# A change to a kernel

A Trainium2 kernel in raw Bass. Each change is traced through the code before it is run; then its result is given, and at the end why.

## The inputs

From the reference program:

~~~python
kernel_name = 'mk_seq_postln_d1_jaxref_r8_3904c6'
_drawn_inputs = setup_inputs
def setup_inputs(seed: int=0):
    np.random.seed(seed)
    _w = jnp.asarray
    def _L0_attn_setup():
        import jax, jax.numpy as jnp
        import numpy as np
        D_MODEL, N_HEADS, BATCH, SEQ = (128, 16, 2, 256)
        def get_freqs(seq, n_dim):
            inv_freq = 1.0 / 10000.0 ** (jnp.arange(0, n_dim, 2, dtype=jnp.float32) / n_dim)
            pos = jnp.arange(seq, dtype=jnp.float32)
            return pos[:, None] * inv_freq[None, :]
        def rope(x, freq):
            cos = jnp.cos(freq)[None, :, None, :]
            sin = jnp.sin(freq)[None, :, None, :]
            x1, x2 = (x[..., ::2], x[..., 1::2])
            r1 = x1 * cos - x2 * sin
            r2 = x1 * sin + x2 * cos
            return jnp.stack([r1, r2], axis=-1).reshape(x.shape)
        key = jax.random.key(seed)
        ks = jax.random.split(key, 5)
        w_scale = 0.01
        return {'x': jax.random.normal(ks[0], (BATCH, SEQ, D_MODEL), dtype=jnp.float32), 'qw': jax.random.normal(ks[1], (D_MODEL, D_MODEL), dtype=jnp.float32) * w_scale, 'kw': jax.random.normal(ks[2], (D_MODEL, D_MODEL), dtype=jnp.float32) * w_scale, 'vw': jax.random.normal(ks[3], (D_MODEL, D_MODEL), dtype=jnp.float32) * w_scale, 'ow': jax.random.normal(ks[4], (D_MODEL, D_MODEL), dtype=jnp.float32) * w_scale}
    _L0_attn_in = _L0_attn_setup()
    def _L0_ffn_setup():
        import jax, jax.numpy as jnp
        import numpy as np
        B, S, D, F, E, K = (4, 256, 128, 512, 4, 2)
        key = jax.random.key(seed)
        k = jax.random.split(key, 6)
        x = jax.random.normal(k[0], (B, S, D), jnp.float32)
        router_w = jax.random.normal(k[1], (D, E), jnp.float32) * D ** (-0.5)
        router_b = jnp.zeros((E,), jnp.float32)
        w1 = jax.random.normal(k[2], (E, D, F), jnp.float32) * 0.02
        w3 = jax.random.normal(k[3], (E, D, F), jnp.float32) * 0.02
        w2 = jax.random.normal(k[4], (E, F, D), jnp.float32) * 0.02
        return {'x': x, 'router_w': router_w, 'router_b': router_b, 'w1': w1, 'w3': w3, 'w2': w2}
    _L0_ffn_in = _L0_ffn_setup()
    _d = {'L0_attn_x': _L0_attn_in['x'], 'L0_attn_qw': _L0_attn_in['qw'], 'L0_attn_kw': _L0_attn_in['kw'], 'L0_attn_vw': _L0_attn_in['vw'], 'L0_attn_ow': _L0_attn_in['ow'], 'L0_ffn_router_w': _L0_ffn_in['router_w'], 'L0_ffn_router_b': _L0_ffn_in['router_b'], 'L0_ffn_w1': _L0_ffn_in['w1'], 'L0_ffn_w3': _L0_ffn_in['w3'], 'L0_ffn_w2': _L0_ffn_in['w2']}
    _x0 = _d['L0_attn_x']
    _d['L0_attn_x'] = jax.random.normal(jax.random.fold_in(jax.random.key(seed), 1), (2, 1024, 128), dtype=_x0.dtype)
    del _x0
    return _d
def setup_inputs(seed=0):
    import zlib
    import numpy as np
    out = dict(_drawn_inputs(seed))
    spreads = {'L0_ffn_router_b': (0.0, 0.8)}
    factors = {'L0_attn_qw': 8.0,
     'L0_attn_kw': 8.0,
     'L0_attn_vw': 8.0,
     'L0_attn_ow': 8.0,
     'L0_ffn_router_w': 8.0,
     'L0_ffn_w1': 6.408,
     'L0_ffn_w3': 6.392,
     'L0_ffn_w2': 6.372}
    for name, (base, spread) in spreads.items():
        noise = np.random.default_rng([zlib.crc32(name.encode()), seed]).standard_normal(out[name].shape)
        drawn = base * np.exp(spread * noise) if base else spread * noise
        out[name] = jnp.asarray(drawn.astype(out[name].dtype))
    for name, factor in factors.items():
        out[name] = (out[name] * factor).astype(out[name].dtype)
    return out
~~~

## The kernel

This version passes the check below. Parts that the changes do not touch are left out, as marked.

~~~python
from contextlib import ExitStack
import numpy as np
import concourse.bass as bass
from concourse import mybir
F32 = mybir.dt.float32
F32R = mybir.dt.float32r
BF16 = mybir.dt.bfloat16
ALU = mybir.AluOpType
ACT = mybir.ActivationFunctionType
AX = mybir.AxisListType
P = 128
B, S, D = 2, 1024, 128
H = 16
DH = D // H
E, F = 4, 512
T = B * S
EPS = 1e-5
GH = 4
QD = P // GH
NG = H // GH
GROUPS = B * NG
CH = 512
NC = S // CH
CHUNKS = T // CH
TI = CH // P
NPR = 2
HR = P // NPR
# ... lines 28 to 38 left out
FT = F // P
UNITS = E * FT
# ... lines 41 to 49 left out
T_UNITS = [(c, kt, h) for c, kt in T_TILES for h in range(GH // t_heads(c, kt))]
T_END = [sum(u[:2] in T_TILES[:t + 1] for u in T_UNITS) for t in range(len(T_TILES))]
NS = len(S_UNITS)
NT = len(T_UNITS)
# ... lines 54 to 60 left out
C_STEPS = 16
C_AT = [2 + 16 * r // 14 for r in range(C_STEPS)]
PROJ_FIRST = 4
# ... lines 64 to 73 left out
E_LAST = 3
WARM = (CH - QB, CH - QB, P)
RES_FROM = 2
def stage_plan(with_s, with_t):
# ... lines 78 to 104 left out
    for x, ((c, kt, h), ahead) in enumerate(t_units):
        at = T_UNITS.index((c, kt, h)) + NT * ahead
        plan.append(("T", c, kt, h, ahead))
        if not with_s and at in C_AT:
# ... lines 109 to 130 left out
def steady_plan(order, done=0):
    s_units, small = iter(S_UNITS), iter([("MROWS", NC - 1), ("MROWS", 0)])
    t_units = iter([(*u, 0) for u in T_UNITS[T_END[done]:]] + [(*u, 1) for u in T_UNITS[:T_END[0]]])
    tiles, use, plan = iter(T_TILES[done + 1 if done else 0:]), iter(range(len(order))), []
    for letter in order:
        if letter == "s":
            plan.append(("S", *next(s_units)))
        if letter == "t":
            plan.append(("T", *next(t_units)))
# ... lines 140 to 146 left out
    return plan + [("END",)]
PROLOGUE = stage_plan(True, False)
STEADY = steady_plan(STEADY_ORDER)
assert [sum(x[0] == k for x in STEADY) for k in ("S", "T", "PV", "MROWS")] == [NS, NT, NPV, 2]
FIRST = steady_plan(FIRST_ORDER, done=TI - 1)
LAST = stage_plan(False, True)
STAGES = [PROLOGUE, FIRST] + [STEADY] * (GROUPS - 2) + [LAST]
JOBS = [(s, step) for s, plan in enumerate(STAGES) for step in plan if step[0] in ("S", "MROWS")]
JOB = {x: i for i, x in enumerate(JOBS)}
NJOBS = len(JOBS)
LAST_JOBS = sum(s < GROUPS for s, _ in JOBS)
def last_score(s, c):
    return JOB[s, ("S", *S_UNITS[sum(SEG_S[:c + 1]) - 1])]
PIECE = 3 * E * F // (GROUPS - 2)
# ... lines 161 to 176 stand in the diff
    ctx = ExitStack()
    with ctx:
        def sb(name, shape, dt=F32):
            return ctx.enter_context(nc.sbuf_tensor(name, shape, dt))
        def sem(name):
            return ctx.enter_context(nc.semaphore(name))
# ... lines 183 to 189 left out
        def halves(ch, e):
            parts = 2 if (ch, e) == (CHUNKS - 1, E - 1) else 1
            return [slice(k * CH // parts, (k + 1) * CH // parts) for k in range(parts)]
        def ring(s, step):
            return small_bank if s == GROUPS else job_bank[JOB[s, step] % SB]
        q_dram = nc.dram_tensor("q_scratch", (B * H * DH, PRODUCTS, S), BF16).ap()
# ... lines 196 to 201 stand in the diff
        tri = sb("tri", [P, 2, E * E])
        wqk = sb("wqk", [P, 4, D])
        wv, wo = sb("wv", [P, D]), sb("wo", [P, D])
        rw, rb = sb("rw", [P, E]), sb("rb", [P, E])
        xT = sb("xT", [P, T])
        x_res = sb("x_res", [P, T // P, D])
        w_raw = sb("w_raw", [P, PIECE])
        w_hi, w_lo = sb("w_hi", [P, 3 * E * F], F32R), sb("w_lo", [P, 3 * E * F], F32R)
        by_sb = sb("by_sb", [P, 2, 2, CH])
        by_cos, by_sin = by_sb[:, 0, :, :], by_sb[:, 1, :, :]
        roped = sb("roped", [P, 2, CH])
        q_flat = [sb(f"q_op{u}", [P, NPR * S], F32R) for u in range(2)]
        q_op = [flat[:, :].bitcast(BF16).rearrange("p (c k i q) -> p c k i q", c=NC, i=2, q=QB) for flat in q_flat]
        k_flat = [sb(f"k_op{u}", [P, NPR * S // 2], F32R) for u in range(2)]
        k_op = [flat[:, :].bitcast(BF16).rearrange("p (r t) -> p r t", r=NPR) for flat in k_flat]
        v_op = [sb(f"v_op{u}", [P, KT, GH, QD]) for u in range(2)]
        num = sb("num", [P, PB, GH, CH])
        early = num[:, 0:PB - 1, :, :].rearrange("p i h t -> p (i h t)").bitcast(BF16)\
            .rearrange("p (n r t) -> p n r t", n=2 * CHUNKS, r=PARTS)
# ... lines 221 to 224 left out
        def rope_part(n, r):
            if n < 2 * NC:
# ... lines 227 to 229 left out
            return late_turn[n - PROJ_FIRST][1].bitcast(BF16)[:, r * CH:(r + 1) * CH]
        maxima = sb("maxima", [P, 2, NPR, S // QB])
        neg_max, rest = sb("neg_max", [P, NPR, NB]), sb("rest", [P, NPR, NB])
# ... lines 233 to 239 stand in the diff
        x1_hi = [q_flat[0][:, ch * CH:(ch + 1) * CH] for ch in range(CHUNKS)]
        x1_lo = [k_flat[ch // 2][:, ch % 2 * CH:(ch % 2 + 1) * CH] for ch in range(CHUNKS)]
        stats, y_stats = (sb(n, [P, TI, 6]) for n in ("stats", "y_stats"))
        mv, y_mv = (sb(n, [P, TI, 2]) for n in ("mv", "y_mv"))
        veps, rstd, y_veps, y_rstd = (sb(n, [P, TI]) for n in ("veps", "rstd", "y_veps", "y_rstd"))
        minus_half = sb("minus_half", [P, TI])
        logits = sb("logits", [P, TI, E])
        gt, ge = sb("gt", [P, TI, E, E]), sb("ge", [P, TI, E, E])
        rank, chosen = sb("rank", [P, TI, E]), sb("chosen", [P, TI, E])
        top, gate_w, second = sb("top", [P, TI]), sb("gate_w", [P, TI, E]), sb("second", [P, TI])
        gates, gates_t = sb("gates", [P, E, TI]), sb("gates_t", [E * TI, P])
        hid_hi, hid_lo = q_flat[1][:, :].rearrange("p (n t) -> p n t", n=HB), sb("hid_lo", [P, HB, CH], F32R)
# ... lines 252 to 255 left out
        ld_v, ld_res, ld_small = (sem(n) for n in ("ld_v", "ld_res", "ld_small"))
        ld_proj = [sem(f"ld_proj_{x}") for x in "qk"]
        ld_tab = [sem(f"ld_tab{c}") for c in range(NC)]
        ld_x = [sem(f"ld_x{ch}") for ch in range(CHUNKS)]
        ld_w = sem("ld_w")
        zeros_stored = sem("zeros_stored")
        ops_filled = sem("ops_filled")
        q_loaded = [[sem(f"q_loaded{u}{c}") for c in range(NC)] for u in range(2)]
        k_loaded = [[sem(f"k_loaded{u}{c}") for c in range(NC)] for u in range(2)]
        v_laid = [sem(f"v_laid{u}") for u in range(2)]
        rot_ready, proj_ready, turned, roped_ready, rest_ready = (sem(n) for n in (
            "rot_ready", "proj_ready", "turned", "roped_ready", "rest_ready"))
        part_ready = [sem(f"part_ready{r}") for r in range(PARTS)]
        late_turned, late_step, late_ready = sem("late_turned"), sem("late_step"), sem("late_ready")
        parts_stored = [[sem(f"parts_stored{i}{x}") for x in "qk"] for i in range(CHUNKS)]
        v_proj, v_cleared, v_copied = (sem(n) for n in ("v_proj", "v_cleared", "v_copied"))
        job_ready, job_read = sem("job_ready"), sem("job_read")
# ... lines 273 to 278 stand in the diff
        w_split, w_hi_done, causal_cleared = sem("w_split"), sem("w_hi_done"), sem("causal_cleared")
        c_mg, c_mgs, c_y, c_var, c_rstd, c_x1, c_x1t, c_hi, c_log, c_lo, c_tanh, c_top = (
            sem(n) for n in ("c_mg", "c_mgs", "c_y", "c_var", "c_rstd", "c_x1", "c_x1t",
                             "c_hi", "c_log", "c_lo", "c_tanh", "c_top"))
        g_turned, g_copied, g_stored = sem("g_turned"), sem("g_copied"), sem("g_stored")
        g_loaded = [[sem(f"g_loaded{i}{e}") for e in range(E)] for i in range(2)]
        c_done, c_x1s = sem("c_done"), sem("c_x1s")
        f_ab, f_silu, f_hid, f_hi, f_lo, f_eo, f_tr, f_y = (sem(n) for n in (
            "f_ab", "f_silu", "f_hid", "f_hi", "f_lo", "f_eo", "f_tr", "f_y"))
        f_w2 = sem("f_w2")
        c_step, f_step = sem("c_step"), sem("f_step")
        f_var, f_rstd, f_z = sem("f_var"), sem("f_rstd"), sem("f_z")
        out_stored = sem("out_stored")
# ... lines 292 to 295 left out
        def load_q(eng, n, u, c):
            for h in range(GH):
                pr, i = divmod(h, 2)
                at = (n * GH + h) * DH
                eng.dma_start(q_op[u][i * HR:i * HR + KROWS, c, pr * NB:(pr + 1) * NB, i, :],
                              q_dram[at:at + DH, :, c * CH:(c + 1) * CH].rearrange("d r t -> (d r) t"))\
# ... lines 302 to 305 left out
        def load_k(eng, n, u, c):
            cols = slice(c * CH, (c + 1) * CH)
            by_pair = k_dram[n * GH * DH:(n + 1) * GH * DH, :, cols].rearrange("(p i d) r t -> i (d r) p t", p=NPR, i=2)
# ... lines 309 to 312 left out
        def _(sp):
            sp.dma_start(wqk[:, 0, :], qw).then_inc(ld_proj[0], 16)
            sp.dma_start(xT[0:P // 2, 0:CH], x_feat[0:P // 2, 0:CH]).then_inc(ld_x[0], 16)
            for ch in range(1, CHUNKS):
                sp.dma_start(xT[:, ch * CH:(ch + 1) * CH], x_feat[:, ch * CH:(ch + 1) * CH]).then_inc(ld_x[ch], 16)
# ... lines 318 to 322 left out
            for dst, src in ((ident[:, :], ident_d), (causal[:, CH - QB:CH], mask_d)):
                sp.dma_start(dst, src).then_inc(ld_small, 16)
# ... lines 325 to 347 left out
            for n in range(2, 2 * NC):
# ... lines 349 to 367 left out
            for dst, src in ((wo[:, :], ow), (rw[:, :], router_w),
                             (tri[:, :, :], tri_d), (rb[:, :], router_b.partition_broadcast(P))):
                sp.dma_start(dst, src).then_inc(ld_small, 16)
            def gather_heads(n):
# ... lines 372 to 381 stand in the diff
                for step in plan:
                    if step[0] == "MROWS":
                        send_rows(s, step, u if step[1] == 0 else v)
# ... lines 385 to 390 stand in the diff
                        if s + 1 == NG:
                            for ch in range(NC, CHUNKS):
# ... lines 393 to 395 left out
                        if s == 2:
                            for block_n in range(PROJ_FIRST, 2 * CHUNKS):
                                store(block_n)
                    if step == ("T", 1, TI, 0, 0):
                        sp.wait_ge(t_ready, NT * n + T_END[2 * TI - 1])
                        load_k(sp, s + 1, v, 0)
                        sp.wait_ge(w_split, 1 + n)
# ... lines 403 to 408 stand in the diff
                        load_k(sp, s + 1, v, 1)
            def spread_gates(ch):
# ... lines 411 to 413 left out
                for e in range(E):
                    sp.dma_start(gate_rows[ch % 2][:, e, :], g_dram[ch, e, :].partition_broadcast(P))\
# ... lines 416 to 421 stand in the diff
                sp.dma_start(out[ch * CH:ch * CH + tiles * P, :].rearrange("(t p) d -> p t d", p=P), z_sb[:, 0:tiles, :])\
                    .then_inc(out_stored, 16)
            for s in range(1, GROUPS + 1):
                stage(STAGES[s], s, s % 2, load=s < GROUPS - 1)
            for ch in range(0, CHUNKS):
# ... lines 427 to 430 left out
            store_out(CHUNKS - 1)
            sp.wait_ge(out_stored, 16 * (CHUNKS + 1) + 16)
        @block.gpsimd
        def _(pool):
# ... lines 435 to 442 left out
            def late_block(k):
                n, r = PROJ_FIRST + k // LATE_STEPS, k % LATE_STEPS
                at = n - PROJ_FIRST
                cols = slice(n // 2 % NC * CH, (n // 2 % NC + 1) * CH)
                by_cos, by_sin = late_turn[at]
                if r == 0:
                    pool.wait_ge(late_turned, at + 1)
                    ins = pool.tensor_tensor(by_cos, by_cos, cos_sb[:, cols], ALU.mult)
# ... lines 451 to 471 left out
            def lay_v(g, b, u):
                pool.tensor_copy(v_op[u][:, :, :, 0:DH],
                                 v_tok[:, bass.ds(b * KT, KT), bass.ds(g * GH * DH, GH * DH)]
                                 .rearrange("p k (h d) -> p k h d", h=GH)).then_inc(v_laid[u], 1)
# ... lines 476 to 492 left out
            def stage(plan, n, u, split=False):
                done = 0
                for step in plan:
# ... lines 496 to 511 left out
                    if kt >= TI * c and h + 1 == GH // t_heads(c, kt):
# ... lines 513 to 516 left out
                        pool.affine_select(out=tile, in_=tile, compare_op=ALU.is_ge, fill=0.0, base=0,
                                           pattern=[[0, GH], [1, P]], channel_multiplier=-1)\
                            .then_inc(masked, 1)
                    if split and step == ("T", 1, 0, 1, 0):
# ... lines 521 to 526 left out
            pool.wait_ge(v_copied, NC)
            lay_v(0, 0, 0)
            stage(PROLOGUE, -1, 0)
            for n in range(GROUPS - 1):
                stage(STAGES[n + 1], n, 1 - n % 2, split=n > 0)
            def between(ch, r, first=False):
                if r == 3:
                    pool.wait_ge(c_var, ch + 1)
                    pool.tensor_tensor(rstd[:, :], veps[:, :], minus_half[:, :], ALU.pow).then_inc(c_rstd, 1)
            def experts(ch, n):
                if 1 <= n <= UNITS and not (ch == CHUNKS - 1 and n == UNITS):
# ... lines 538 to 542 left out
                if n == RSTD_STEP:
                    pool.wait_ge(f_var, ch + 1)
                    pool.tensor_tensor(y_rstd[:, :], y_veps[:, :], minus_half[:, :], ALU.pow).then_inc(f_rstd, 1)
            pool.wait_ge(ops_filled, 5)
# ... lines 547 to 560 stand in the diff
        @block.scalar
        def _(act):
            act.dma_start(wqk[:, 2, :], kw).then_inc(ld_proj[1], 16)
            act.dma_start(xT[P // 2:P, 0:CH], x_feat[P // 2:P, 0:CH]).then_inc(ld_x[0], 16)
# ... lines 565 to 583 left out
            def copy_turns(n):
                act.wait_ge(proj_ready, n + 1)
                pair, at = 3 + 2 * (n % 2), n - PROJ_FIRST
                act.activation(late_turn[at][0], bank[pair][:, :], ACT.Copy)
                act.activation(late_turn[at][1], bank[pair + 1][:, :], ACT.Copy).then_inc(late_turned, 1)
# ... lines 589 to 606 left out
            for ch in range(NC):
# ... lines 608 to 610 left out
            def stage(plan, n, split=False):
                scale = float(DH) ** -0.5
                for step in plan:
                    if split and step == ("T", 1, 0, 0, 0):
# ... lines 615 to 617 left out
                    if step[0] == "T":
# ... lines 619 to 629 left out
                                       ACT.Exp, scale=scale).then_inc(t_exped, 1)
                    if step[0] == "OCOPY":
                        _, c, ahead = step
# ... lines 633 to 639 stand in the diff
                            if ch == 0:
                                for stored in parts_stored[NC]:
                                    act.wait_ge(stored, PARTS * 16)
# ... lines 643 to 645 left out
                    if step[0] == "C" and step[1] == 12:
                        between(0, 0, 0, step[1])
                    if step[0] == "E":
                        experts_hi(0, step[1])
                        experts_silu(0, step[1])
            for n in range(-1, GROUPS - 1):
                stage(STAGES[n + 1], n, split=n > 0)
            def between(ch, b, c, r):
                turns = bank[7]
                if r == 7:
                    act.wait_ge(c_x1t, 1 + ch + 1)
                    act.activation(x1_hi[ch], turns[:, :], ACT.Copy).then_inc(c_hi, 1)
                if r == 8:
                    act.wait_ge(c_log, 1 + ch)
                    act.wait_ge(c_lo, 1 + ch + 1)
                    act.wait_ge(f_y, (ch - 1) * E + 1)
                    act.activation(x1_tw[:, :], turns[:, :], ACT.Copy).then_inc(c_x1s, 1)
                if r == 12:
                    act.wait_ge(c_top, 1 + ch + 1)
                    act.wait_ge(c_done, ch * 2 + 1)
                    act.activation(gate_w[:, :, :], logits[:, :, :], ACT.Tanh).then_inc(c_tanh, 1)
            def experts_hi(ch, n):
                if 1 <= n <= UNITS:
                    m = n - 1
                    act.wait_ge(f_hid, ch * UNITS + m + 1 + 2)
                    act.wait_ge(f_w2, ch * UNITS + m + 1)
                    act.activation(hid_hi[:, m % HB, :], hid[:, m % HB, :], ACT.Copy).then_inc(f_hi, 1)
            def experts_silu(ch, n):
                if n < UNITS:
                    act.wait_ge(f_ab, ch * UNITS + n + 1)
                    act.wait_ge(f_hid, ch * UNITS + n + 1)
# ... lines 677 to 695 stand in the diff
                for n in range(HEAD, HEAD + UNITS):
                    both(n, i)
            for n in range(HEAD, Z_STEP + 1):
                experts_hi(CHUNKS - 1, n)
                experts_silu(CHUNKS - 1, n)
            act.wait_ge(f_z, 1 + CHUNKS + 1)
            act.dma_start(out[T - CH // 2:T, :].rearrange("(t p) d -> p t d", p=P), z_sb[:, TI // 2:TI, :])\
                .then_inc(out_stored, 16)
        @block.vector
        def _(dve):
# ... lines 706 to 708 left out
            steps = [0]
            def step_done(ins, looped=None):
                steps[0] += 1
                ins.then_inc(dve_step, 1)
                dve.wait_ge(dve_step, steps[0])
# ... lines 714 to 720 left out
            for u in range(2):
                dve.memset(v_op[u][:, :, :, DH:2 * DH], 1.0).then_inc(v_cleared, 1)
# ... lines 723 to 726 left out
            def turns_of(n):
# ... lines 728 to 735 left out
                dve.tensor_tensor(by_cos[:, n % 2, :], bank[pair][:, :], cos_sb[:, cols], ALU.mult)
                dve.tensor_tensor(by_sin[:, n % 2, :], bank[pair + 1][:, :], sin_sb[:, cols], ALU.mult)\
# ... lines 738 to 757 left out
            sum_of_turns(2)
            turns_of(3)
            first_rest(2)
# ... lines 761 to 768 stand in the diff
                        width = s_width(j, half)
                        if s > 0 and c not in seen:
                            seen.add(c)
                            dve.wait_ge(max_split, NC * (s - 1) + c + 1)
                        job = JOB[s, step]
                        dve.wait_ge(job_ready, job + 1)
                        for i, pr in enumerate(prs):
                            at = slice(i * width, (i + 1) * width)
                            if half == c:
                                if j == 0 and i == 0 and plan is PROLOGUE:
                                    dve.wait_ge(ld_small, 16 * 2)
                                ins = dve.tensor_tensor_reduce(
                                    masked_s[job % SB][:, at], ring(s, step)[:, at], causal[:, CH - width:CH],
                                    1.0, LOWEST, ALU.add, ALU.max, maxima[:, half, pr, j:j + 1])
                            else:
                                ins = dve.tensor_reduce(maxima[:, half, pr, j:j + 1], ring(s, step)[:, at],
# ... lines 785 to 794 left out
                        dve.tensor_copy(max_rows[c][:, :], ring(s, step)[0:NPR * PARTS * NB, 0:P]).then_inc(job_read, 1)
                    if step[0] == "C":
# ... lines 797 to 802 stand in the diff
                for i in range(TI):
                    dve.bn_stats(stats[:, i, :], src(i)).then_inc(step_sem, 1)
# ... lines 805 to 810 left out
            def normalise(src, dst, done_sem, mv, rstd, tiles=range(TI)):
                for i in tiles:
                    ins = dve.tensor_scalar(dst(i), src(i), mv[:, i, 0:1], rstd[:, i:i + 1], ALU.subtract, ALU.mult)
                ins.then_inc(done_sem, 1)
            def between(ch, r, first=False):
# ... lines 816 to 819 left out
                    dve.wait_ge(c_step, ch * C_CHAIN + k)
                k = 1 + 2 * TI
# ... lines 822 to 832 stand in the diff
                                           x_res[:, bass.ds(ch * TI, TI), :].rearrange("p i d -> p (i d)"), ALU.add), 1)
                if r == 2:
# ... lines 835 to 848 left out
                a = logits[:, :, :].unsqueeze(2).broadcast_to([P, TI, E, E])
                z = logits[:, :, :].unsqueeze(3).broadcast_to([P, TI, E, E])
                upper = tri[:, 0:1, :].broadcast_to([P, TI, E * E])
                lower = tri[:, 1:2, :].broadcast_to([P, TI, E * E])
# ... lines 853 to 857 left out
                if r == 9:
                    dve.wait_ge(c_log, 1 + ch + 1)
                    then(dve.tensor_tensor(logits[:, :, :], turns[:, 0:TI * E].rearrange("p (i e) -> p i e", i=TI),
                                           rb[:, :].unsqueeze(1).broadcast_to([P, TI, E]), ALU.add), k + 1)
# ... lines 862 to 869 left out
                if r == 11:
# ... lines 871 to 875 left out
                    dve.scalar_tensor_tensor(logits[:, :, :], second[:, :].unsqueeze(2).broadcast_to([P, TI, E]), -0.5,
                                             logits[:, :, :], ALU.mult, ALU.add).then_inc(c_top, 1)
                if r == 13:
                    dve.wait_ge(c_tanh, ch + 1)
                    dve.tensor_scalar(gate_w[:, :, :], gate_w[:, :, :], 0.5, 0.5, ALU.mult, ALU.add)\
# ... lines 881 to 883 left out
                    dve.tensor_tensor(gates[:, :, :].rearrange("p e t -> p t e"), gate_w[:, :, :], chosen[:, :, :],
                                      ALU.mult).then_inc(c_done, 1)
# ... lines 886 to 889 left out
            def experts(ch, n):
                if n < UNITS:
                    dve.wait_ge(f_silu, ch * UNITS + n + 1)
                    dve.wait_ge(f_lo, ch * UNITS + n + 1)
                    dve.tensor_tensor(hid[:, n % HB, :], bank[2 * (n % 2) + 1][:, :], silu_sb[:, n % 2, :],
                                      ALU.mult).then_inc(f_hid, 1)
                if ch == CHUNKS - 1 and n == UNITS:
# ... lines 897 to 902 left out
                if n >= EO_STEP and (n - EO_STEP) % FT == 0 and n < EO_STEP + UNITS:
                    e = (n - EO_STEP) // FT
                    if e == 0:
                        dve.wait_ge(c_x1s, ch + 1)
                    dve.wait_ge(g_loaded[ch % 2][e], 16 * (ch // 2 + 1))
                    dve.wait_ge(f_w2, ch * UNITS + FT * (e + 1) + HB)
# ... lines 909 to 926 stand in the diff
                    dve.wait_ge(out_stored, ch * 16 + 16)
                    dve.wait_ge(f_rstd, ch + 1)
                    for k, half in enumerate(halves(ch, E - 1)):
                        normalise(lambda i: bank[6 + k][:, i * D:(i + 1) * D], lambda i: z_sb[:, i, :], f_z,
                                  y_mv, y_rstd, range(half.start // P, half.stop // P))
            dve.wait_ge(ld_small, 16 * 6)
            dve.wait_ge(ld_res, 16 * CHUNKS)
# ... lines 934 to 947 stand in the diff
        @block.tensor
        def _(pe):
# ... lines 950 to 954 left out
            def project(n):
# ... lines 956 to 962 left out
                for turn in range(2):
                    if ch == 0:
                        pe.wait_ge(rot_ready if turn else ld_proj[is_k], is_k + 1 if turn else 16)
                    ins = pe.matmul(bank[3 + 2 * (n % 2) + turn][:, :], wqk[:, 2 * is_k + turn, :],
                                    xT[:, ch * CH:(ch + 1) * CH], start=True, stop=True)
                ins.then_inc(proj_ready, 1)
            def project_v(ch):
# ... lines 970 to 974 left out
                for i in range(TI):
                    ins = pe.matmul(bank[2][:, i * D:(i + 1) * D],
                                    xT[:, ch * CH + i * P:ch * CH + (i + 1) * P], wv[:, :], start=True, stop=True)
# ... lines 978 to 987 left out
            def stage(plan, s, u, turn_u):
# ... lines 989 to 995 left out
                for step in plan:
# ... lines 997 to 1011 left out
                    if plan is PROLOGUE and step == ("T", 0, 0, 0, 1):
                        pe.wait_ge(v_copied, CHUNKS)
                        pe.wait_ge(late_turned, 2 * CHUNKS - PROJ_FIRST)
                    if step[0] == "T":
# ... lines 1016 to 1023 left out
                        for pr in range(h, h + each):
                            for i in range(2):
                                rows = slice(i * HR, (i + 1) * HR)
# ... lines 1027 to 1032 left out
                    if step[0] == "PV":
# ... lines 1034 to 1038 left out
                        if kt == 0:
                            pe.wait_ge(o_copied, 1 + NC * g + c)
                        pe.wait_ge(t_exped, TB + NT * g + T_END[t])
                        if kt >= TI * c:
                            pe.wait_ge(masked, NC * TI * g + kt + 1)
# ... lines 1044 to 1048 left out
                    if step[0] == "MROWS":
# ... lines 1050 to 1053 left out
                        pe.wait_ge(max_split, NC * g + c + 1)
                        pe.wait_ge(job_read, JOB[s, step] + (SB if s == GROUPS else 1))
# ... lines 1056 to 1067 left out
            def between(ch, r, first=False):
                turns = bank[0] if first else bank[7]
                if r == 14:
                    pe.wait_ge(c_done, 1 + 2 * ch + 2)
                    pe.wait_ge(job_read, SB + NJOBS)
                    pe.transpose(bank[7][0:E * TI, 0:P], gates[:, :, :].rearrange("p e t -> p (e t)"), ident[:, :])\
                        .then_inc(g_turned, 1)
                if r == 1:
                    pe.wait_ge(c_mgs, ch + 1)
                    pe.wait_ge(g_copied, ch)
                    pe.wait_ge(c_top, 1 + ch)
                    for i in range(TI):
                        ins = pe.matmul(turns[:, i * D:(i + 1) * D], mg_t[:, i * P:(i + 1) * P], wo[:, :],
                                        start=True, stop=True)
                    ins.then_inc(c_y, 1)
                if r == 6:
                    pe.wait_ge(c_x1, 1 + ch + 1)
                    for i in range(TI):
                        ins = pe.transpose(turns[:, i * P:(i + 1) * P], x1_w[:, i * P:(i + 1) * P], ident[:, :])
                    ins.then_inc(c_x1t, 1)
                if r == 8:
                    pe.wait_ge(c_x1s, ch + 1)
                    for i in range(TI):
                        ins = pe.matmul(turns[:, i * E:(i + 1) * E], x1_tw[:, i * P:(i + 1) * P], rw[:, :],
                                        start=True, stop=True)
                    ins.then_inc(c_log, 1)
            def experts(ch, n):
                if n < UNITS:
# ... lines 1096 to 1098 left out
                    for w in range(2):
                        at = slice(w * E * F + n * P, w * E * F + (n + 1) * P)
                        for k, (ws, xs) in enumerate(((w_hi, x1_hi), (w_hi, x1_lo), (w_lo, x1_hi))):
                            ins = pe.matmul(bank[2 * (n % 2) + w][:, :], ws[:, at], xs[ch],
                                            start=k == 0, stop=k == 2)
                    ins.then_inc(f_ab, 1)
                if W2_LAG <= n < UNITS + W2_LAG:
                    m = n - W2_LAG
                    e, f = divmod(m, FT)
# ... lines 1108 to 1110 left out
                    at = slice(2 * E * F + m * P, 2 * E * F + (m + 1) * P)
                    for k, (ws, hs) in enumerate(((w_hi, hid_hi), (w_lo, hid_hi), (w_hi, hid_lo))):
                        if k == 2:
                            pe.wait_ge(f_lo, ch * UNITS + m + 1 + HB)
                        ins = pe.matmul(bank[4 + e % 2][:, :], ws[:, at], hs[:, m % HB, :],
                                        start=f == 0 and k == 0, stop=f == FT - 1 and k == 2)
                    ins.then_inc(f_w2, 1)
                if n == TR_STEP:
                    pe.wait_ge(f_z, ch + 1)
                    if ch == CHUNKS - 1:
                        pe.wait_ge(g_copied, CHUNKS)
                    for k, half in enumerate(halves(ch, E - 1)):
# ... lines 1123 to 1127 left out
            pe.wait_ge(w_split, 1 + GROUPS - 2)
            pe.wait_ge(ld_small, 16 * 6)
            stage(LAST, GROUPS, 0, 0)
# ... lines 1131 to 1144 stand in the diff
def kernel(**inputs):
    import concourse.bacc as bacc
    from concourse.bass_utils import run_bass_kernel_spmd
    x = np.ascontiguousarray(inputs["L0_attn_x"])
    tokens = x.reshape(T, D)
    w1 = inputs["L0_ffn_w1"].transpose(1, 0, 2).reshape(D, E * F)
    w3 = inputs["L0_ffn_w3"].transpose(1, 0, 2).reshape(D, E * F)
    w2 = inputs["L0_ffn_w2"].reshape(E * FT, P, D).transpose(1, 0, 2).reshape(P, E * F)
    inv_freq = np.float32(1.0) / np.float32(10000.0) ** (np.arange(0, DH, 2, dtype=np.float32) / np.float32(DH))
    freq = (np.arange(S, dtype=np.float32)[:, None] * inv_freq[None, :]).astype(np.float32)
    row = (np.arange(D) % DH) // 2
    arrays = {
        "x_tok": tokens, "x_feat": np.ascontiguousarray(tokens.T),
# ... lines 1158 to 1160 left out
        "cos_t": np.cos(freq).T[row], "sin_t": np.sin(freq).T[row],
        "ident": np.eye(P, dtype=np.float32),
        "mask": np.where(np.arange(QB)[None, :] > (np.arange(P) % QB)[:, None], np.float32(MASKED), np.float32(0)),
        "tri": np.broadcast_to(np.stack([np.triu(np.ones((E, E), np.float32), 1).ravel(),
                                         np.tril(np.ones((E, E), np.float32), -1).ravel()]), (P, 2, E * E)),
    }
    arrays = {n: np.ascontiguousarray(a) for n, a in arrays.items()}
    nc = bacc.Bacc("TRN2", target_bir_lowering=False, num_devices=1)
    args = [nc.dram_tensor(f"in_{n}", a.shape, mybir.dt.from_np(a.dtype), kind="ExternalInput").ap()
            for n, a in arrays.items()]
    out = nc.dram_tensor("out_tokens", (T, D), F32, kind="ExternalOutput").ap()
    transformer_block(nc, *args, out)
    r = run_bass_kernel_spmd(nc, [{f"in_{n}": a for n, a in arrays.items()}], core_ids=[0])
    return r.results[0]["out_tokens"].reshape(B, S, D)
~~~

## The check

Each version is built for the chip and then run in the instruction-level simulator with its race detector on. The run must end, and the outputs must be finite and agree with the reference within bounds. A version can fail by a data race, a semaphore race, a deadlock, NaN or inf, wrong values, a read of memory that it has not written, or a refusal by the build. The simulator fills memory that was never written with NaN and refuses most reads of bytes that still belong to an earlier tile.

## Change 1, to the kernel above

~~~diff
--- before.py
+++ after.py
@@ -161,16 +161,21 @@
 assert NPV % PB == 0
 W2_LAG = 3
 EO_STEP = FT - 1 + W2_LAG
-TR_STEP = EO_STEP + UNITS - FT + 1
-STAT_STEP = TR_STEP + 1
-VAR_STEP = RSTD_STEP = STAT_STEP + 1
-Z_STEP = VAR_STEP + 1
+TR_STEP = EO_STEP + UNITS - FT + 3
+STAT_STEP = TR_STEP
+VAR_STEP = STAT_STEP + 2
+RSTD_STEP = VAR_STEP + 1
+Z_STEP = RSTD_STEP + 1
+RDEN_STEP = 9
 HEAD = Z_STEP + 1 - UNITS
-NEXT_AT = E_LAST
-def next_steps(n, i):
-    r = n - NEXT_AT
-    return [(i + 1 + r // UNITS, r % UNITS)] if i + 1 + r // UNITS < CHUNKS else []
-assert C_STEPS <= UNITS and EO_STEP + UNITS >= Z_STEP
+PE_NEXT = {1: 3, 6: 10, 8: 13, 14: 18}
+DVE_NEXT = {0: 1, 1: 3, 2: 4, 3: 5, 5: 8, 7: 11, 9: 13, 10: 14, 11: 15, 13: 17, 14: 18}
+ACT_NEXT = {7: 11, 8: 12, 12: 16}
+POOL_NEXT = {3: 6}
+def next_steps(n, i, table):
+    at = i * UNITS + n
+    return [(ch, r) for ch in range(1, CHUNKS) for r, step in table.items() if (ch - 1) * UNITS + step == at]
+assert C_STEPS <= UNITS and STAT_STEP < EO_STEP + 1 + UNITS
 def transformer_block(nc, x_tok, x_feat, qw, kw, vw, ow, router_w, router_b, w_all,
                       cos_t, sin_t, ident_d, mask_d, tri_d, out):
     nc.disable_value_cache = True
@@ -196,6 +201,8 @@
         k_dram = nc.dram_tensor("k_scratch", (B * H * DH, PRODUCTS, S), BF16).ap()
         z_dram = nc.dram_tensor("zeros", (PARTS, S), BF16).ap()
         g_dram = nc.dram_tensor("gate_scratch", (CHUNKS, E, CH), F32).ap()
+        den_dram = nc.dram_tensor("den_scratch", (B, H, S), F32).ap()
+        rden_dram = nc.dram_tensor("rden_scratch", (B, H, S), F32).ap()
         turns_sb = sb("turns_sb", [P, 2, S])
         cos_sb, sin_sb = turns_sb[:, 0, :], turns_sb[:, 1, :]
         ident, ident_b = sb("ident", [P, P]), sb("ident_b", [P, P], BF16)
@@ -233,7 +240,7 @@
         max_part = [sb(f"max_part{c}", [P, PARTS, NPR, NB], BF16) for c in range(NC)]
         max_rows = [sb(f"max_rows{c}", [NPR * PARTS * NB, P], BF16) for c in range(NC)]
         o_sb = [sb(f"o_sb{i}", [P, S]) for i in range(2)]
-        o_all, den_all = xT, sb("den_all", [P, T])
+        o_all, rden_all, den_sb = xT, sb("rden_all", [P, T]), sb("den_sb", [P, B, P])
         v_tok = sb("v_tok", [P, T // P, D])
         mg_t, x1_w, x1_tw, resid = (sb(n, [P, CH]) for n in ("mg_t", "x1_w", "x1_tw", "resid"))
         causal, masked_s = resid, (x1_tw, mg_t, x1_w)
@@ -273,6 +280,9 @@
         t_ready, t_exped = sem("t_ready"), sem("t_exped")
         masked, pv_done, o_copied = sem("masked"), sem("pv_done"), sem("o_copied")
         heads_in = [[sem(f"heads_in{b}{i}") for i in range(2)] for b in range(B)]
+        den_stored = [[sem(f"den_stored{b}{i}") for i in range(2)] for b in range(B)]
+        den_loaded, den_turned, rden_stored, rden_loaded = ([sem(f"{n}{b}") for b in range(B)] for n in (
+            "den_loaded", "den_turned", "rden_stored", "rden_loaded"))
         max_split, max_joined, split_step, ident_cast = sem("max_split"), sem("max_joined"), sem("split_step"), sem("ident_cast")
         rows_loaded = [sem(f"rows_loaded{c}") for c in range(NC)]
         dve_step = sem("dve_step")
@@ -372,10 +382,24 @@
                 b, g = divmod(n, NG)
                 sp.wait_ge(o_copied, 1 + NC * (n + 1))
                 for h in range(GH):
-                    for k, dst in enumerate((o_all, den_all)):
-                        at, rows = g * QD + h * DH, h * QD + k * DH
-                        sp.dma_start(dst[at:at + DH, b * S:(b + 1) * S], o_sb[n % 2][rows:rows + DH, :])\
-                            .then_inc(heads_in[b][n % 2], 16)
+                    at = g * QD + h * DH
+                    sp.dma_start(o_all[at:at + DH, b * S:(b + 1) * S], o_sb[n % 2][h * QD:h * QD + DH, :])\
+                        .then_inc(heads_in[b][n % 2], 16)
+                sp.dma_start(den_dram[b, g * GH:(g + 1) * GH, :], o_sb[n % 2][DH:P:QD, :])\
+                    .then_inc(den_stored[b][n % 2], 16)
+            def load_den(b):
+                for i in range(2):
+                    sp.wait_ge(den_stored[b][i], 16 * (NG // 2))
+                sp.dma_start(den_sb[:, b, :], den_dram[b, :, :].rearrange("h (k t) -> (h k) t", t=P))\
+                    .then_inc(den_loaded[b], 16)
+            def store_rden(b):
+                sp.wait_ge(den_turned[b], 1)
+                sp.dma_start(rden_dram[b, :, :].rearrange("h (k t) -> (h k) t", t=P), den_sb[:, b, :])\
+                    .then_inc(rden_stored[b], 16)
+            def spread_rden(b):
+                sp.wait_ge(rden_stored[b], 16)
+                sp.dma_start(rden_all[:, b * S:(b + 1) * S], rden_dram[b, :, :].unsqueeze(1).broadcast_to([H, DH, S]))\
+                    .then_inc(rden_loaded[b], 16)
             def stage(plan, s, u, load=False):
                 n = s - 1
                 v = 1 - u
@@ -385,6 +409,10 @@
                     if not load:
                         if step == ("T", 1, TI, 0, 0):
                             gather_heads(n - 1)
+                            if s == GROUPS - 1:
+                                store_rden(0)
+                        if step == ("END",) and s == GROUPS - 1:
+                            spread_rden(0)
                         continue
                     if step == ("T", 1, 0, 0, 0):
                         sp.wait_ge(t_ready, NT * n + SEG_T[0])
@@ -403,6 +431,8 @@
                         sp.dma_start(w_raw[:, :], w_all[:, bass.ds(n * PIECE, PIECE)]).then_inc(ld_w, 16)
                         if n > 0:
                             gather_heads(n - 1)
+                        if n == NG + 1:
+                            load_den(0)
                     if step == ("END",):
                         sp.wait_ge(t_ready, NT * n + NT)
                         load_q(sp, s + 1, v, 1)
@@ -416,6 +446,9 @@
                         .then_inc(g_loaded[ch % 2][e], 16)
                 if ch == 0:
                     gather_heads(GROUPS - 1)
+                    load_den(B - 1)
+                    store_rden(B - 1)
+                    spread_rden(B - 1)
             def store_out(ch):
                 tiles = TI // 2 if ch == CHUNKS - 1 else TI
                 sp.wait_ge(f_z, 1 + ch + 1)
@@ -547,14 +580,14 @@
             stage(LAST, GROUPS - 1, 0)
             for n in range(E_LAST, HEAD):
                 experts(0, n)
-                for step in next_steps(n, 0):
+                for step in next_steps(n, 0, POOL_NEXT):
                     between(*step)
             for i in range(0, CHUNKS - 1):
                 for n in range(HEAD, HEAD + UNITS):
                     if n >= UNITS:
                         experts(i + 1, n - UNITS)
                     experts(i, n)
-                    for step in next_steps(n, i):
+                    for step in next_steps(n, i, POOL_NEXT):
                         between(*step)
             for n in range(HEAD, Z_STEP + 1):
                 experts(CHUNKS - 1, n)
@@ -633,7 +666,8 @@
                         act.wait_ge(pv_done, PB + NPV * (n + ahead) + (TI if c == 0 else NPV))
                         g = n + ahead
                         if g > 1 and c == 0:
-                            act.wait_ge(heads_in[(g - 2) // NG][g % 2], 16 * 2 * GH * ((g - 2) % NG // 2 + 1))
+                            act.wait_ge(heads_in[(g - 2) // NG][g % 2], 16 * GH * ((g - 2) % NG // 2 + 1))
+                            act.wait_ge(den_stored[(g - 2) // NG][g % 2], 16 * ((g - 2) % NG // 2 + 1))
                         act.activation(o_sb[g % 2][:, c * CH:(c + 1) * CH], o_bank[:, :], ACT.Copy).then_inc(o_copied, 1)
                         if RES_FROM <= n < RES_FROM + CHUNKS and c == 0:
                             ch = n - RES_FROM
@@ -677,19 +711,14 @@
                     act.activation(silu_sb[:, n % 2, :], bank[2 * (n % 2)][:, :], ACT.Silu).then_inc(f_silu, 1)
             stage(LAST, GROUPS - 1)
             def both(n, i):
-                steps = next_steps(n, i)
-                for ch, r in steps:
-                    if r == 1:
-                        between(ch, ch // NC, ch % NC, r)
-                experts_hi(i, n)
                 if n >= UNITS:
                     experts_hi(i + 1, n - UNITS)
-                for ch, r in steps:
-                    if r != 1:
-                        between(ch, ch // NC, ch % NC, r)
+                experts_hi(i, n)
                 experts_silu(i, n)
                 if n >= UNITS:
                     experts_silu(i + 1, n - UNITS)
+                for ch, r in next_steps(n, i, ACT_NEXT):
+                    between(ch, ch // NC, ch % NC, r)
             for n in range(E_LAST, HEAD):
                 both(n, 0)
             for i in range(0, CHUNKS - 1):
@@ -761,8 +790,13 @@
             sum_of_turns(3)
             third_part(2)
             first_rest(3)
+            def turn_den(b):
+                dve.wait_ge(den_loaded[b], 16)
+                dve.reciprocal(den_sb[:, b, :], den_sb[:, b, :]).then_inc(den_turned[b], 1)
             def stage(plan, s):
                 seen, done = set(), 0
+                if s == GROUPS - 1:
+                    turn_den(0)
                 for step in plan:
                     if step[0] == "S":
                         _, c, prs, j, half = step
@@ -797,6 +831,8 @@
                         between(0, step[1], first=True)
                     if step[0] == "E":
                         experts(0, step[1])
+                        for next_step in next_steps(step[1], 0, DVE_NEXT):
+                            between(*next_step)
             for s in range(GROUPS):
                 stage(STAGES[s], s)
             def statistics(src, step_sem):
@@ -822,11 +858,10 @@
                 if r == 0:
                     b, at = ch // NC, slice(ch * CH, (ch + 1) * CH)
                     for i in range(2):
-                        dve.wait_ge(heads_in[b][i], 16 * GH * NG)
+                        dve.wait_ge(heads_in[b][i], 16 * GH * (NG // 2))
+                    dve.wait_ge(rden_loaded[b], 16)
                     dve.wait_ge(c_y, 1 + ch)
-                    dve.reciprocal(den_all[:, at], den_all[:, at]).then_inc(c_mg, 1)
-                    dve.wait_ge(c_mg, ch + 1)
-                    dve.tensor_tensor(mg_t[:, :], o_all[:, at], den_all[:, at], ALU.mult).then_inc(c_mgs, 1)
+                    dve.tensor_tensor(mg_t[:, :], o_all[:, at], rden_all[:, at], ALU.mult).then_inc(c_mgs, 1)
                 if r == 1:
                     dve.wait_ge(c_y, 1 + ch + 1)
                     then(dve.tensor_tensor(resid[:, :], turns[:, :],
@@ -909,18 +944,22 @@
                     for k, half in enumerate(halves(ch, e)):
                         dve.tensor_tensor(gated[:, e % 2, half], bank[4 + e % 2][:, half], gate_rows[ch % 2][:, e, half],
                                           ALU.mult).then_inc(f_eo, 1)
+                if n > EO_STEP and (n - EO_STEP) % FT == 1 and n < EO_STEP + 1 + UNITS:
+                    e = (n - EO_STEP) // FT
                     for k, half in enumerate(halves(ch, e)):
                         dve.wait_ge(f_eo, 2 + ch * E + e + 1 + k)
                         if e > 0:
                             dve.wait_ge(f_y, ch * E + e)
                         dve.tensor_tensor(sum_t[:, half], gated[:, e % 2, half], (sum_t if e else x1_tw)[:, half],
                                           ALU.add).then_inc(f_y, 1)
-                if n == STAT_STEP:
-                    for i in range(TI):
+                if n in (STAT_STEP, STAT_STEP + 1):
+                    for i in range(TI // 2 * (n - STAT_STEP), TI // 2 * (n - STAT_STEP + 1)):
                         k = i * P // halves(ch, E - 1)[0].stop
                         if i * P == halves(ch, E - 1)[k].start:
                             dve.wait_ge(f_tr, ch + 1 + k)
                         dve.bn_stats(y_stats[:, i, :], bank[6 + k][:, i * D:(i + 1) * D]).then_inc(f_step, 1)
+                if (ch, n) == (0, RDEN_STEP):
+                    turn_den(B - 1)
                 if n == VAR_STEP:
                     variance(f_step, ch * (2 * TI), f_var, y_stats, y_mv, y_veps)
                 if n == Z_STEP:
@@ -934,14 +973,14 @@
             stage(LAST, GROUPS)
             for n in range(E_LAST, HEAD):
                 experts(0, n)
-                for step in next_steps(n, 0):
+                for step in next_steps(n, 0, DVE_NEXT):
                     between(*step)
             for i in range(0, CHUNKS - 1):
                 for n in range(HEAD, HEAD + UNITS):
                     if n >= UNITS:
                         experts(i + 1, n - UNITS)
                     experts(i, n)
-                    for step in next_steps(n, i):
+                    for step in next_steps(n, i, DVE_NEXT):
                         between(*step)
             for n in range(HEAD, Z_STEP + 1):
                 experts(CHUNKS - 1, n)
@@ -1131,14 +1170,14 @@
             pe.wait_ge(job_read, SB + NJOBS)
             for n in range(E_LAST, HEAD):
                 experts(0, n)
-                for step in next_steps(n, 0):
+                for step in next_steps(n, 0, PE_NEXT):
                     between(*step)
             for i in range(0, CHUNKS - 1):
                 for n in range(HEAD, HEAD + UNITS):
                     if n >= UNITS:
                         experts(i + 1, n - UNITS)
                     experts(i, n)
-                    for step in next_steps(n, i):
+                    for step in next_steps(n, i, PE_NEXT):
                         between(*step)
             for n in range(HEAD, Z_STEP + 1):
                 experts(CHUNKS - 1, n)
~~~

### Trace

1. The diff, in order.
 - Constants: UNITS=16, FT=4, EO_STEP=6. TR_STEP 19→21, STAT_STEP 20→21, VAR_STEP 21→23, RSTD_STEP 21→24, Z_STEP 22→25, HEAD 7→10. Four step tables replace one offset.
 - New DRAM `den_dram`, `rden_dram`; `den_all` becomes `rden_all`, plus `den_sb` [P,2,128]. Twelve new semaphores.
 - SP: `gather_heads` sends numerators plus one denominator row per head; `load_den`, `store_rden`, `spread_rden` are new.
 - Pool, ACT, DVE, PE: loops take tables. ACT: new waits at OCOPY, `both` reordered.
 - DVE: `turn_den`, a `between` call in E steps, r=0 without its reciprocal, the expert add one step later, statistics over two steps.

2. Constants. The assert gives 16<=16 and 21<23. The first loop runs n=3..9, then i=0 covers at=10..25, i=1 26..41, i=2 42..57. Each `at` occurs once. Chunk 3's last entry is 32+18=50, so all entries are visited. DVE has 0:1, below E_LAST=3. Is it lost? E steps 0..2 now call `next_steps(step[1], 0, DVE_NEXT)`, so it runs there. The smallest PE, ACT and Pool entries are 3, 11 and 6.

3. Does a table miss an r? PE's printed branches are 1, 6, 8, 14; ACT's 7, 8, 12; Pool's 3. All are listed. DVE prints 0, 1, 2, 9, 11, 13; other branches are left out, so its set cannot be confirmed.

4. Denominator store. `o_sb[n % 2][DH:P:QD, :]` takes partitions 8, 40, 72, 104: four rows, matching `den_dram[b, g*GH:(g+1)*GH, :]`. `dve.memset(v_op[u][:, :, :, DH:2 * DH], 1.0)` makes row h*32+8 a denominator. Only dim 0 steps partitions.

5. Counts. `heads_in[b][i]` receives 4 DMAs for each of two groups: 128 = 16*GH*(NG//2). `den_stored[b][i]` reaches 32 = 16*(NG//2). ACT for g=2 waits 64 and 16 before rewriting `o_sb[0]`; for g=7, (5%4)//2+1=1 gives 64 and 16 on b=1, parity 1. Two groups cannot mix increments, because the next gather waits on an `o_copied` that follows this wait. The separate denominator read also gets its own WAR wait.

6. Batch 0 chain. At s=6, n=5=NG+1: groups 0..3 were gathered by n=4, and `load_den(0)` waits for both stores. DVE enters s=7 and waits `den_loaded[0]`. Could SP need DVE's stage 7 to reach that load? Its printed waits there are `t_ready` of n=5, `w_split` 6, and `o_copied` 11 through `gather_heads(4)`; those belong to stage 6 or earlier on PE, ACT and Pool. SP then waits `den_turned[0]` inside s=7, and DVE supplies it at that stage's start. `spread_rden(0)` stands before `continue` at END of s=7. Chunk 0's C steps are in LAST, after it. No cycle appears.

7. Batch 1 chain. `spread_gates(0)` issues the gate loads, gathers group 7, loads den, then waits `den_turned[1]`. DVE gives that at `(0, 9)`, in the first loop. DVE's gate needs before then are `g_loaded[0][0]` at n=6, already issued. Chunk 2's r=0 falls at at=17 and waits `rden_loaded[1]`. Chunk 1's gates are needed at at=22, after SP is freed at 9.

8. Shapes. [16,1024] viewed as (h k) by t is [128,128], fitting `den_sb[:, b, :]`. The spread pairs [128,1024] with [16,8,1024], partition h*8+d, equal to `g*QD+h*DH+d` for `o_all`. Is unequal rank accepted? `load_q` already pairs a three-dimensional destination with `"d r t -> (d r) t"`. Element order agrees; the destination itself keeps partitions in dim 0, and a source may repeat. The DRAM round trips wait on the full 16, which the Trainium skill's DMA page requires before dependent reads.

9. r=0. `dve.wait_ge(c_y, 1 + ch)` keeps `mg_t` until PE has finished the previous chunk. Input is `rden_all`, filled only by the awaited DMA. The removed `c_mg` increment had a printed waiter only in the removed line; other uses may be in left-out lines. An earlier chunk-1 r=0 at E1 touches only `mg_t`; LAST has no S work using its masked alias.

10. Expert adds. EO is at 6, 10, 14, 18; adds at 7, 11, 15, 19 with e=(n-6)//4 = 0, 1, 2, 3; 23 is excluded by `n < EO_STEP + 1 + UNITS`. `f_eo` is awaited before `gated` is read, and `f_y` before `sum_t` is reread. Could chunk i+1 overwrite `sum_t` before PE transposes it? Its first add is n=23, while DVE waits `f_tr` at n=21. This also guards `gated[1]`. `x1_tw`: ACT r=8 at 12 waits `f_y >= (ch-1)*E+1`, the add at 7.

11. Statistics. n=21 takes i=0,1; n=22 takes i=2,3. In the last chunk i=2 gives k=1 and waits `f_tr` ch+2. Variance 23, Pool power 24, normalise 25 follow `f_var` and `f_rstd`. PE at 21 waits `f_z` for bank 6 and, for the last chunk, `g_copied >= 4` for bank 7.

12. Bank 7, chunk 1: PE r=6 at 10, ACT r=7 at 11, DVE r=7 at 11, ACT r=8 at 12 after `c_lo`, PE r=8 at 13 after `c_x1s`, DVE r=9 at 13 after `c_log`, PE r=14 at 18. Chunk 2's r=1 at 19 waits `g_copied` 2 and `c_top` 3. The order is by semaphores. Does ACT's later `between` loop? ACT at 11 needs DVE hid(10) and PE f_ab(11), both ahead of DVE's r=7. PE's m=8 there needs EO 0 from n=6. ACT at 16 waits `c_top` from DVE at 15; DVE at 17 waits `c_tanh` from 16. Each points backwards.

13. ACT `both`: at n=17, hi(i+1,1) runs and hi(i,17) is empty; silu(i+1) remains in order. At n=16, hi(i+1,0) is empty and hi(i,16) runs. Counts stay monotonic.

14. Space: `den_sb` adds 1 KiB per partition; several buffers are left out, so no total can be formed. Twelve more semaphores on about 107 visible stay below the 256 on the core, of which some are reserved. `turn_den` is an ordinary SBUF reciprocal.

15. No printed line yields a fault. The riskiest new access is `sum_t` being rewritten by the next chunk; `dve.wait_ge(f_tr, ch + 1 + k)` closes it. Remaining doubt lies in DVE's unseen branches, SBUF space and the ranks of the broadcast DMA. The forecast is a pass.

Verdict before the run: it passes the check (chance of passing: 84 in 100).

### Result

The version passed the check. It also gave the right result on a Trainium2 chip.

## Why change 1 passed

A near version failed with a semaphore race:

~~~text
SemaphoreRace: Activation (I-1555) waits for semaphore $158 den_stored1 >= 32, which can be met by SP (I-361) (incremented it to 32) and also by SP (I-374) (incremented it to 48): on hardware the wait may pass after either.
~~~

From that version to this one:

~~~diff
--- before.py
+++ after.py
@@ -281,6 +281,7 @@
         masked, pv_done, o_copied = sem("masked"), sem("pv_done"), sem("o_copied")
         heads_in = [[sem(f"heads_in{b}{i}") for i in range(2)] for b in range(B)]
-        den_stored, den_loaded, den_turned, rden_stored, rden_loaded = ([sem(f"{n}{b}") for b in range(B)] for n in (
-            "den_stored", "den_loaded", "den_turned", "rden_stored", "rden_loaded"))
+        den_stored = [[sem(f"den_stored{b}{i}") for i in range(2)] for b in range(B)]
+        den_loaded, den_turned, rden_stored, rden_loaded = ([sem(f"{n}{b}") for b in range(B)] for n in (
+            "den_loaded", "den_turned", "rden_stored", "rden_loaded"))
         max_split, max_joined, split_step, ident_cast = sem("max_split"), sem("max_joined"), sem("split_step"), sem("ident_cast")
         rows_loaded = [sem(f"rows_loaded{c}") for c in range(NC)]
@@ -385,7 +386,9 @@
                     sp.dma_start(o_all[at:at + DH, b * S:(b + 1) * S], o_sb[n % 2][h * QD:h * QD + DH, :])\
                         .then_inc(heads_in[b][n % 2], 16)
-                sp.dma_start(den_dram[b, g * GH:(g + 1) * GH, :], o_sb[n % 2][DH:P:QD, :]).then_inc(den_stored[b], 16)
+                sp.dma_start(den_dram[b, g * GH:(g + 1) * GH, :], o_sb[n % 2][DH:P:QD, :])\
+                    .then_inc(den_stored[b][n % 2], 16)
             def load_den(b):
-                sp.wait_ge(den_stored[b], 16 * NG)
+                for i in range(2):
+                    sp.wait_ge(den_stored[b][i], 16 * (NG // 2))
                 sp.dma_start(den_sb[:, b, :], den_dram[b, :, :].rearrange("h (k t) -> (h k) t", t=P))\
                     .then_inc(den_loaded[b], 16)
@@ -665,5 +668,5 @@
                         if g > 1 and c == 0:
                             act.wait_ge(heads_in[(g - 2) // NG][g % 2], 16 * GH * ((g - 2) % NG // 2 + 1))
-                            act.wait_ge(den_stored[(g - 2) // NG], 16 * ((g - 2) % NG + 1))
+                            act.wait_ge(den_stored[(g - 2) // NG][g % 2], 16 * ((g - 2) % NG // 2 + 1))
                         act.activation(o_sb[g % 2][:, c * CH:(c + 1) * CH], o_bank[:, :], ACT.Copy).then_inc(o_copied, 1)
                         if RES_FROM <= n < RES_FROM + CHUNKS and c == 0:
~~~

The easiest place to break was the new store of denominator rows out of `o_sb`. ACT may rewrite `o_sb[g % 2]` only after the store of group g-2 has landed. In the near version all groups of a batch shared one semaphore, and for g=7 ACT waited `16 * ((g - 2) % NG + 1)` = 32, meant for group 5's store. The message matches: `den_stored1 >= 32` could be met by the increment to 32 and by another to 48. The second is likely group 6's store, since the message gives only ids.

Nothing that the detector credits orders that store after the wait, or after both increments that the wait counts. `gather_heads(6)` needs only `o_copied` 15, and the second copy of group 6 gives that before ACT reaches its wait for g=7.

Here `.then_inc(den_stored[b][n % 2], 16)` splits the count by parity. Group 5 uses `den_stored[1][1]`, where g=7 waits for 16. The next increment there is group 7's, whose gather waits `o_copied` 17, reached only after both copies of group 7 and so after the wait. `load_den` waits for 32 on both parities, the final count. The rule comes from the message; the Trainium skill's DMA page warns likewise that two DMAs in flight on one semaphore can fill each other's count.

The trace in hindsight. The forecast was right. Step 5 decided it, with the correct counts 64 and 16 for g=2 and for g=7. Its reason, "the next gather waits on an o_copied that follows this wait", is false as worded: for g=7 the next gather is group 6's, which waits 15, already reached before the wait. It holds only for the next gather of the same parity, group 7's, which waits 17. The worded reason would also have cleared the near version. Steps 3, 12 and 15 leaned on DVE branches left out, step 14 on an incomplete space total, and the `gated[1]` remark in step 10 on PE lines left out. The pass settles the doubts about space, the broadcast DMA's ranks and the step tables' ordering.

To carry over. When a change adds a DMA store out of a double-buffered tile and a wait that guards its reuse, check for each awaited count whether the other buffer's store can increment the same semaphore while ordered neither after that wait nor after the increments that it counts; if it can, look for one semaphore per buffer.
